# A change to a kernel

A Trainium2 kernel in Tile for eight cores. Each change is traced through the code before it is run; then its result is given, and at the end why.

## The inputs

From the reference program:

~~~python
kernel_name = 'mk_vit_tower_d1_tok_img768_r4_74b49c'
~~~

The reference program's inputs, by name, type and shape, before any split over the cores:

~~~text
x: bfloat16 [64, 3, 224, 224]
L0_tok_w_proj: bfloat16 [768, 192]
L0_tok_b_proj: bfloat16 [192]
L0_tok_ln_gamma: bfloat16 [192]
L0_tok_ln_beta: bfloat16 [192]
L0_attn_w_qkv: bfloat16 [192, 576]
L0_attn_w_proj: bfloat16 [192, 192]
L0_attn_b_proj: bfloat16 [192]
L0_ffn_w1: bfloat16 [12, 192]
L0_ffn_w2: bfloat16 [3072, 12]
L0_ffn_w_mfc: bfloat16 [3072, 192]
L0_ffn_w_proj: bfloat16 [192, 3072]
~~~

## The kernel

This version passes the check below.

~~~python
import concourse.bass as bass
from concourse import mybir
from concourse.kernels.custom_comms.operand import get_peer_info
from concourse.libnrt import PhysicalAddress, logical_to_physical_core_id
F32 = mybir.dt.float32
BF = mybir.dt.bfloat16
HF = mybir.dt.float16
I16 = mybir.dt.int16
U32 = mybir.dt.uint32
A = mybir.AluOpType
AF = mybir.ActivationFunctionType
AX = mybir.AxisListType
PSUM = bass.MemoryType.PSUM
NG = 2
NB = 4
TT = 7
GT = TT * 128
E = 192
NF = 24
NJ = 6
EPS = 1e-5
NTOK = 196.0
KTOP = 768.0
ITERS = 5
TH = 7
TD = 4
def input_shard_spec():
    return {"x": (("core_a", "core_b", "hbm"), None, None, None)}
def kernel(tc, ins, outs):
    nc = tc.nc
    out = outs[0]
    x = ins["x"]
    V, S, G, P = nc.vector, nc.scalar, nc.gpsimd, nc.tensor
    with (
        tc.sbuf_pool(name="const", bufs=1) as cp,
        tc.sbuf_pool(name="grp", bufs=2) as gp,
        tc.sbuf_pool(name="wrk", bufs=3) as wp,
        tc.psum_pool(name="acc", bufs=2) as pa,
        tc.psum_pool(name="rot", bufs=4) as ps,
        tc.psum_pool(name="sel", bufs=1) as pk,
        tc.tile_pool(name="dram", bufs=1, space=bass.MemoryType.DRAM) as dp,
    ):
        cnt = [0]
        def small(dt=F32):
            cnt[0] += 1
            return ps.tile([128, 512 if dt == F32 else 1024], dt, tag="rot", name=f"sm{cnt[0]}")
        def side(dt=F32):
            cnt[0] += 1
            return pa.tile([128, 512 if dt == F32 else 1024], dt, tag="acc", name=f"sd{cnt[0]}")
        def tiny(dt=F32, g=0):
            cnt[0] += 1
            return pk.tile([128, 512 if dt == F32 else 1024], dt, tag=f"sel{g}", name=f"tn{cnt[0]}")
        table = dp.tile([3072, 2 * E], BF, name="table")
        XR = cp.tile([128, 3 * 10752], BF, name="XR")
        X = XR[0:112, 0:10752].rearrange("p (c f) -> p c f", c=3)
        Xp = XR[0:112, 10752:21504].rearrange("p (c w f) -> p c w f", c=3, w=14)
        pT = XR[:, 21504:32256].rearrange("p (k t b j) -> p k t b j", k=6, t=TT, b=8)
        wpj = [XR[:, i * 3072:(i + 1) * 3072].rearrange("p (n t) -> p t n", t=NF) for i in range(2)]
        mT = XR[:, 21504:27648].rearrange("p (t k n) -> p t k n", t=NF, k=2)
        wm = XR[:, 27648:32256].rearrange("p (t e) -> p t e", t=NF)
        wtok = cp.tile([128, 6, E], BF, name="wtok")
        gam = cp.tile([128, E], BF, name="gam")
        bet = cp.tile([128, E], BF, name="bet")
        btok = cp.tile([128, E], BF, name="btok")
        bprj = cp.tile([128, E], BF, name="bprj")
        wqkv = cp.tile([128, 2, 576], BF, name="wqkv")
        wpA = cp.tile([128, E], BF, name="wpA")
        wpB = cp.tile([128, E], BF, name="wpB")
        w1n = cp.tile([12, E], BF, name="w1n")
        w2n = cp.tile([128, 288], BF, name="w2n")
        ids = []
        for dt, nm_ in ((BF, "idb"), (HF, "idh"), (F32, "idf")):
            t = cp.tile([128, 128], dt, name=nm_)
            G.memset(t[:], 0.0)
            G.affine_select(out=t[:], in_=t[:], compare_op=A.not_equal, fill=1.0, base=0,
                            pattern=[[-1, 128]], channel_multiplier=1)
            ids.append(t)
        idb, idh, idf = ids
        epst = cp.tile([128, 1], F32, name="epst")
        V.memset(epst[:], EPS)
        scr = cp.tile([128, 1], F32, name="scr")
        S.activation(out=scr[:], in_=epst[:], func=AF.Sqrt)
        for c in range(3):
            for hf in range(2):
                eng = nc.scalar if hf else nc.sync
                eng.dma_start(out=X[hf * 56:(hf + 1) * 56, c, :],
                              in_=x[hf * 4:hf * 4 + 4, c, :, :].rearrange("b (p y) w -> b p (y w)", y=16))
        warm = cp.tile([128, 512], BF, name="warm")
        V.memset(warm[:], 0.0)
        wps = pa.tile([128, 512], F32, tag="acc", name="wps")
        for i in range(15):
            P.matmul(wps[:], lhsT=warm[:, 0:128], rhs=warm[:], start=True, stop=True)
        G.memset(btok[:], 0.0)
        G.memset(bprj[:], 0.0)
        G.memset(wqkv[0:64, 1, :], 0.0)
        nc.scalar.dma_start(out=wtok[:], in_=ins["L0_tok_w_proj"][:].rearrange("(k p) e -> p k e", p=128))
        nc.sync.dma_start(out=btok[0:1, :], in_=ins["L0_tok_b_proj"][:].unsqueeze(0))
        nc.sync.dma_start(out=gam[:], in_=ins["L0_tok_ln_gamma"][:].partition_broadcast(128))
        nc.sync.dma_start(out=bet[:], in_=ins["L0_tok_ln_beta"][:].partition_broadcast(128))
        nc.sync.dma_start(out=wqkv[:, 0, :], in_=ins["L0_attn_w_qkv"][0:128, :])
        nc.sync.dma_start(out=wqkv[64:128, 1, :], in_=ins["L0_attn_w_qkv"][128:192, :])
        nc.sync.dma_start(out=wpA[:], in_=ins["L0_attn_w_proj"][0:128, :])
        for hh in range(2):
            nc.sync.dma_start(out=wpB[hh * 64:(hh + 1) * 64, :], in_=ins["L0_attn_w_proj"][128:192, :])
        nc.sync.dma_start(out=bprj[0:1, :], in_=ins["L0_attn_b_proj"][:].unsqueeze(0))
        nc.sync.dma_start(out=w1n[:], in_=ins["L0_ffn_w1"][:, :])
        nc.sync.dma_start(out=w2n[:], in_=ins["L0_ffn_w2"][:].rearrange("(n t) j -> n (t j)", t=NF))
        nc.sync.dma_start(out=table[:, 0:E], in_=ins["L0_ffn_w_mfc"][:, :])
        G.memset(pT[:, :, :, :, 28:32].rearrange("p k t b j -> p (k t b) j"), 0.0)
        ones = cp.tile([128, 128], BF, name="ones")
        G.memset(ones[:], 0.0)
        G.memset(ones[0:1, :], 1.0)
        ohf = cp.tile([128, NB], F32, name="ohf")
        G.memset(ohf[:], 1.0)
        G.affine_select(out=ohf[:], in_=ohf[:], compare_op=A.is_ge, fill=0.0, base=0,
                        pattern=[[-32, NB]], channel_multiplier=1)
        G.affine_select(out=ohf[:], in_=ohf[:], compare_op=A.is_ge, fill=0.0, base=27,
                        pattern=[[32, NB]], channel_multiplier=-1)
        oh = cp.tile([128, NB], HF, name="oh")
        V.tensor_copy(oh[:], ohf[:])
        xTs, yAs, yBs, sxs, pls = [], [], [], [], []
        for g in range(NG):
            t = cp.tile([128, 2, GT], HF, name=f"xT{g}")
            G.memset(t[0:64, 1, :], 0.0)
            xTs.append(t)
            t = cp.tile([128, GT], BF, name=f"yA{g}")
            G.memset(t[:], 0.0)
            yAs.append(t)
            t = cp.tile([128, GT], BF, name=f"yB{g}")
            G.memset(t[:], 0.0)
            yBs.append(t)
            t = cp.tile([128, 2, NB], HF, name=f"sx{g}")
            G.memset(t[:], 0.0)
            sxs.append(t)
            t = cp.tile([128, 2, NB], F32, name=f"pl{g}")
            G.memset(t[:], 0.0)
            pls.append(t)
        wmts = []
        for i in range(4):
            t = cp.tile([128, 4, 128], BF, name=f"wmt{i}")
            wmts.append(t)
        w1T = cp.tile([128, 2, 8, 12], F32, name="w1T")
        G.memset(w1T[:], 0.0)
        w2b = cp.tile([96, 3, 128], F32, name="w2b")
        wpT = cp.tile([128, NF, E], BF, name="wpT")
        def prep_small():
            t = tiny(BF)
            P.transpose(out=t[:, 0:12], in_=w1n[:, 0:128], identity=idb[0:12, 0:12])
            P.transpose(out=t[:, 12:24], in_=w1n[:, 64:192], identity=idb[0:12, 0:12])
            V.tensor_copy(w1T[:, 0, :, :], t[:, 0:12].unsqueeze(1).broadcast_to([128, 8, 12]))
            V.tensor_copy(w1T[64:128, 1, :, :], t[64:128, 12:24].unsqueeze(1).broadcast_to([64, 8, 12]))
            t = tiny(BF)
            for q in range(3):
                P.transpose(out=t[0:96, q * 128:(q + 1) * 128], in_=w2n[:, q * 96:(q + 1) * 96], identity=idb[:])
            S.copy(w2b[:], t[0:96, 0:384].rearrange("p (q n) -> p q n", q=3))
        def prep_wp():
            for i in range(6):
                t = side(BF)
                for u in range(4):
                    for k in range(2):
                        P.transpose(out=t[:, u * E + k * 64:u * E + k * 64 + 128], in_=wpj[k][:, 4 * i + u, :],
                                    identity=idb[:])
                S.copy(wpT[:, 4 * i:4 * i + 4, :], t[:, 0:768].rearrange("p (t e) -> p t e", t=4))
                if i % 3 == 2:
                    a, b = 4 * i - 8, 4 * i + 4
                    nc.sync.dma_start(out=table[:, E:2 * E].rearrange("(n t) e -> n t e", t=NF)[:, a:b, :],
                                      in_=wpT[:, a:b, :])
                yield
        def prep_mT():
            for i in range(6):
                t = side(BF)
                for u in range(4):
                    for k in range(2):
                        P.transpose(out=t[:, (2 * u + k) * 128:(2 * u + k + 1) * 128],
                                    in_=wm[:, 4 * i + u, k * 64:k * 64 + 128], identity=idb[:])
                eng = V.tensor_copy if i % 2 else S.copy
                eng(mT[:, 4 * i:4 * i + 4, :, :].rearrange("p t k n -> p (t k n)"), t[:])
                yield
        def rstd_of(mv, n, tag):
            sd = wp.tile([128, n], F32, tag=tag + "sd", name=tag + "sd")
            S.activation(out=sd[:], in_=mv[:, :, 1], func=AF.Sqrt, bias=epst[:])
            rs = wp.tile([128, n], F32, tag=tag + "rs", name=tag + "rs")
            V.reciprocal(rs[:], sd[:])
            nm = wp.tile([128, n], F32, tag=tag + "nm", name=tag + "nm")
            V.scalar_tensor_tensor(out=nm[:], in0=mv[:, :, 0], scalar=-1.0, in1=rs[:], op0=A.mult, op1=A.mult)
            return rs, nm
        def stats(src, mv, k):
            st = wp.tile([128, 6], F32, tag="bst", name="bst")
            V.bn_stats(out=st[:], in_=src)
            V.bn_aggr(out=mv[:, k, :], in_=st[:])
        def patches():
            for c in range(3):
                V.tensor_copy(Xp[:, c, :, :].rearrange("p w (y x) -> p w y x", x=16),
                              X[:, c, :].rearrange("p (y w x) -> p w y x", y=16, w=14))
                for h in range(2):
                    k = c * 2 + h
                    for w in range(2):
                        t = small(BF)
                        for t7 in range(TT):
                            P.transpose(out=t[:, t7 * 112:(t7 + 1) * 112],
                                        in_=Xp[:, c, w * 7 + t7, h * 128:(h + 1) * 128], identity=idb[0:112, 0:112])
                        eng = V.tensor_copy if (2 * k + w) % 3 == 0 else S.copy
                        eng(pT[:, k, :, :, w:28:2],
                            t[:, 0:784].rearrange("p (t b j) -> p t b j", t=TT, b=8))
                        wps = side()
                        P.matmul(wps[0:112, :], lhsT=idb[0:112, 0:112], rhs=X[:, c, 0:512], start=True, stop=True)
                        yield
        def tok(g, h, alloc):
            for u in range(4):
                tl = [t for t in (2 * u, 2 * u + 1) if t < TT]
                n = len(tl)
                z = alloc()
                for i, t in enumerate(tl):
                    zo = z[:, i * E:(i + 1) * E]
                    for k in range(6):
                        P.matmul(zo, lhsT=pT[:, k, t, 4 * g:4 * g + 4, :].rearrange("p b j -> p (b j)"),
                                 rhs=wtok[:, k, :], start=(k == 0), stop=False)
                    P.matmul(zo, lhsT=ones[:], rhs=btok[:], start=False, stop=True)
                mv = wp.tile([128, n, 2], F32, tag=f"mvz{n}", name="mvz")
                for i in range(n):
                    stats(z[:, i * E:(i + 1) * E], mv, i)
                rs, nm = rstd_of(mv, n, f"z{n}")
                hu = h[:, 2 * u:2 * u + n, :]
                for i in range(n):
                    S.activation(out=h[:, 2 * u + i, :], in_=z[:, i * E:(i + 1) * E], func=AF.Identity,
                                 scale=rs[:, i:i + 1], bias=nm[:, i:i + 1])
                eng = G if g else V
                eng.tensor_tensor(out=hu, in0=hu, in1=gam[:].unsqueeze(1).broadcast_to([128, n, E]), op=A.mult)
                eng.tensor_tensor(out=hu, in0=hu, in1=bet[:].unsqueeze(1).broadcast_to([128, n, E]), op=A.add)
                yield
        def norm_T(g, src, xn, xT, alloc):
            for t0, n in ((0, 4), (4, 3)):
                mv = wp.tile([128, n, 2], F32, tag=f"mvn{n}", name="mvn")
                for i in range(n):
                    stats(src[:, t0 + i, :], mv, i)
                rs, nm = rstd_of(mv, n, f"n{n}")
                tp = alloc(HF)
                for i in range(n):
                    if i % 2:
                        S.activation(out=xn[:, t0 + i, :], in_=src[:, t0 + i, :], func=AF.Identity,
                                     scale=rs[:, i:i + 1], bias=nm[:, i:i + 1])
                    else:
                        V.tensor_scalar(out=xn[:, t0 + i, :], in0=src[:, t0 + i, :], scalar1=rs[:, i:i + 1],
                                        scalar2=nm[:, i:i + 1], op0=A.mult, op1=A.add)
                    P.transpose(out=tp[:, i * 128:(i + 1) * 128], in_=xn[:, t0 + i, 0:128], identity=idh[:])
                    P.transpose(out=tp[:, 512 + i * 128:512 + (i + 1) * 128], in_=xn[:, t0 + i, 64:192],
                                identity=idh[:])
                c0, c1 = t0 * 128, (t0 + n) * 128
                S.copy(xT[:, 0, c0:c1], tp[:, 0:n * 128])
                (S.copy if g else V.tensor_copy)(xT[64:128, 1, c0:c1], tp[64:128, 512:512 + n * 128])
                yield
        def toks(xT, kb, b0, nb):
            return xT[:, kb, :].rearrange("p (t b j) -> p t b j", t=TT, b=NB)[:, :, b0:b0 + nb, 0:28]
        def sums(xn, dst, sc, alloc):
            sp = alloc()
            for b, (c0, c1) in enumerate(((0, 128), (64, 192))):
                for t in range(TT):
                    P.matmul(sp[0:c1 - c0, b * NB:(b + 1) * NB], lhsT=xn[:, t, c0:c1], rhs=oh[:],
                             start=(t == 0), stop=(t == TT - 1))
            V.tensor_scalar(out=dst[:, 0, :], in0=sp[:, 0:NB], scalar1=sc, scalar2=None, op0=A.mult)
            V.tensor_scalar(out=dst[64:128, 1, :], in0=sp[64:128, NB:2 * NB], scalar1=sc, scalar2=None, op0=A.mult)
        def attn(g, h, h2, xn, xT):
            def asums():
                sx = sxs[g]
                sums(xn, sx, 1.0, small)
                sqk = small()
                for qk in range(2):
                    for kb in range(2):
                        P.matmul(sqk[:, qk * 6:qk * 6 + 4], lhsT=wqkv[:, kb, qk * E:qk * E + 128], rhs=sx[:, kb, :],
                                 start=(kb == 0), stop=(kb == 1))
                for qk in range(2):
                    for pr in range(2):
                        for kb in range(2):
                            P.matmul(sqk[pr * 64:(pr + 1) * 64, qk * 6 + 4:qk * 6 + 6],
                                     lhsT=wqkv[:, kb, qk * E + 128:(qk + 1) * E], rhs=sx[:, kb, 2 * pr:2 * pr + 2],
                                     start=(kb == 0), stop=(kb == 1))
                ssum = wp.tile([128, 2, 6], F32, tag="ssum", name="ssum")
                V.tensor_copy(ssum[:], sqk[:, 0:12].rearrange("p (a i) -> p a i", a=2))
                ssp = wp.tile([128, 6], F32, tag="ssp", name="ssp")
                V.tensor_tensor(out=ssp[:], in0=ssum[:, 0, :], in1=ssum[:, 1, :], op=A.mult)
                return ssp
            def im(ap, i):
                return ap.rearrange("p (t b j) -> p t b j", t=TT, b=2)[:, :, i, :]
            def mm(pr):
                cnt[0] += 1
                qkv = [small() for _ in range(3)]
                for m in (1, 0, 2):
                    for kb in range(2):
                        if pr < 2:
                            P.matmul(qkv[m][:, 0:392], lhsT=wqkv[:, kb, m * E:m * E + 128], rhs=toks(xT, kb, 2 * pr, 2),
                                     start=(kb == 0), stop=(kb == 1))
                        else:
                            for p2 in range(2):
                                P.matmul(qkv[m][p2 * 64:(p2 + 1) * 64, 0:392], lhsT=wqkv[:, kb, m * E + 128:(m + 1) * E],
                                         rhs=toks(xT, kb, 2 * p2, 2), start=(kb == 0), stop=(kb == 1))
                return [t[:, 0:392] for t in qkv]
            def ew1(pr, q, k, v):
                base = 2 * pr
                k2 = wp.tile([128, 392], BF, tag="k2", name="k2")
                jk = wp.tile([128, 392], BF, tag="jk", name="jk")
                for i in range(2):
                    S.activation(out=im(k2[:], i), in_=im(k, i), func=AF.Square,
                                 accum_out=ssq[:, 1, base + i:base + i + 1])
                for i in range(2):
                    S.activation(out=im(jk[:], i), in_=im(q, i), func=AF.Square,
                                 accum_out=ssq[:, 0, base + i:base + i + 1])
                y1 = wp.tile([128, 392], BF, tag="y1", name="y1")
                V.tensor_tensor(out=y1[:], in0=q, in1=k2[:], op=A.mult)
                return y1
            def ew2(pr, v, y1):
                base = 2 * pr
                sl = slice(base, base + 2)
                pp = wp.tile([128, 2, 2], F32, tag="pp", name="pp")
                S.activation(out=pp[:], in_=ssq[:, :, sl], func=AF.Sqrt)
                t1 = wp.tile([128, 2], F32, tag="t1", name="t1")
                V.scalar_tensor_tensor(out=t1[:], in0=pp[:, 0, :], scalar=NTOK, in1=pp[:, 1, :], op0=A.mult, op1=A.mult)
                V.tensor_tensor(out=t1[:], in0=t1[:], in1=ssp[:, sl], op=A.add)
                V.tensor_tensor(out=t1[:], in0=t1[:], in1=pp[:, 1, :], op=A.mult)
                sc = wp.tile([128, 2], F32, tag="sc", name="sc")
                V.reciprocal(sc[:], t1[:])
                vs = wp.tile([128, 392], BF, tag="vs", name="vs")
                for i in range(2):
                    S.activation(out=im(vs[:], i), in_=im(v, i), func=AF.Copy, scale=sc[:, i:i + 1])
                v4 = vs[:].rearrange("p (t b j) -> p t b j", t=TT, b=2)
                y4 = y1[:].rearrange("p (t b j) -> p t b j", t=TT, b=2)
                for p2 in range(2):
                    if pr < 2 and p2:
                        continue
                    r = slice(0, 128) if pr < 2 else slice(p2 * 64, (p2 + 1) * 64)
                    b0 = 2 * pr if pr < 2 else 2 * p2
                    dst = (yA if pr < 2 else yB)[r, :].rearrange("p (t b j) -> p t b j", t=TT, b=NB)
                    V.tensor_tensor(out=dst[:, :, b0:b0 + 2, 0:28], in0=v4[r], in1=y4[r], op=A.mult)
            yA, yB = yAs[g], yBs[g]
            ssq = wp.tile([128, 2, 6], F32, tag="ssq", name="ssq")
            a0 = mm(0)
            yield
            y0 = ew1(0, *a0)
            yield
            a1 = mm(1)
            yield
            ssp = asums()
            yield
            y1_ = ew1(1, *a1)
            yield
            ew2(0, a0[2], y0)
            yield
            a2 = mm(2)
            yield
            ew2(1, a1[2], y1_)
            yield
            y2_ = ew1(2, *a2)
            yield
            ew2(2, a2[2], y2_)
            yield
            for u in range(4):
                tl = [t for t in (2 * u, 2 * u + 1) if t < TT]
                n = len(tl)
                z = small()
                for i, t in enumerate(tl):
                    zo = z[:, i * E:(i + 1) * E]
                    P.matmul(zo, lhsT=yA[:, t * 128:(t + 1) * 128], rhs=wpA[:], start=True, stop=False)
                    P.matmul(zo, lhsT=yB[:, t * 128:(t + 1) * 128], rhs=wpB[:], start=False, stop=False)
                    if u % 2:
                        P.matmul(zo, lhsT=idh[:], rhs=h[:, t, :], start=False, stop=False)
                    P.matmul(zo, lhsT=ones[:], rhs=bprj[:], start=False, stop=True)
                zv = z[:, 0:n * E].rearrange("p (t e) -> p t e", t=n)
                if u % 2:
                    S.copy(h2[:, 2 * u:2 * u + n, :], zv)
                else:
                    V.tensor_tensor(out=h2[:, 2 * u:2 * u + n, :], in0=zv, in1=h[:, 2 * u:2 * u + n, :], op=A.add)
                yield
        def topk(g, xn, idxl, NI, mkf):
            pl = pls[g]
            sums(xn, pl, 1.0 / NTOK, lambda: tiny(g=g))
            yield
            rp = tiny(g=g)
            for b in range(2):
                P.matmul(rp[0:96, 0:NB], lhsT=w1T[:, b, :, :].rearrange("p c j -> p (c j)"), rhs=pl[:, b, :],
                         start=(b == 0), stop=(b == 1))
            rl = wp.tile([96, 8, NB], F32, tag=f"rl{g}", name="rl", bufs=2)
            V.scalar_tensor_tensor(out=rl[:], in0=rp[0:96, 0:NB].unsqueeze(1).broadcast_to([96, 8, NB]), scalar=0.0,
                                   in1=kmask[:], op0=A.max, op1=A.mult)
            yield
            cps = tiny(g=g)
            for q in range(3):
                P.matmul(cps[q * 32:(q + 1) * 32, 0:128], lhsT=rl[:].rearrange("p c b -> p (c b)"), rhs=w2b[:, q, :],
                         start=True, stop=True)
            s12 = wp.tile([96, 2], F32, tag=f"s12{g}", name="s12", bufs=2)
            jka = wp.tile([96, 128], BF, tag=f"jka{g}", name="jka", bufs=2)
            S.activation(out=jka[:], in_=cps[0:96, 0:128], func=AF.Copy, accum_out=s12[:, 0:1])
            S.activation(out=jka[:], in_=cps[0:96, 0:128], func=AF.Square, accum_out=s12[:, 1:2])
            ck = wp.tile([96, 128], F32, tag=f"ck{g}", name="ck", bufs=2)
            V.tensor_tensor(out=ck[:], in0=cps[0:96, 0:128], in1=tbi[:], op=A.add)
            yield
            mo = tiny(g=g)
            P.matmul(mo[0:96, 0:2], lhsT=bonesf[:], rhs=s12[:], start=True, stop=True)
            yield
            mu = wp.tile([96, 2], F32, tag=f"mu{g}", name="mu", bufs=2)
            V.tensor_scalar(out=mu[:], in0=mo[0:96, 0:2], scalar1=1.0 / 3072, scalar2=None, op0=A.mult)
            mq = wp.tile([96, 1], F32, tag=f"mq{g}", name="mq", bufs=2)
            V.scalar_tensor_tensor(out=mq[:], in0=mu[:, 0:1], scalar=-1.0, in1=mu[:, 0:1], op0=A.mult, op1=A.mult)
            vr = wp.tile([96, 1], F32, tag=f"vr{g}", name="vr", bufs=2)
            V.scalar_tensor_tensor(out=vr[:], in0=mu[:, 1:2], scalar=1.00001, in1=mq[:], op0=A.mult, op1=A.add)
            sd = wp.tile([96, 1], F32, tag=f"tsd{g}", name="tsd", bufs=2)
            S.activation(out=sd[:], in_=vr[:], func=AF.Sqrt, bias=tiny_eps[:])
            lo = wp.tile([96, 1], F32, tag=f"lo{g}", name="lo", bufs=2)
            V.scalar_tensor_tensor(out=lo[:], in0=sd[:], scalar=-0.5777, in1=mu[:, 0:1], op0=A.mult, op1=A.add)
            th = wp.tile([96, TH], F32, tag=f"th{g}", name="th", bufs=2)
            V.scalar_tensor_tensor(out=th[:], in0=cks[:, 0, :], scalar=sd[:], in1=lo[:].broadcast_to([96, TH]),
                                   op0=A.mult, op1=A.add)
            ks = wp.tile([96, ITERS, TH], F32, tag=f"ks{g}", name="ks", bufs=2)
            V.tensor_scalar(out=ks[:], in0=cks[:], scalar1=sd[:], scalar2=None, op0=A.mult)
            jnk = wp.tile([96, 128], BF, tag=f"jnk{g}", name="jnk", bufs=2)
            step = None
            for it in range(ITERS):
                last = it == ITERS - 1
                cn = wp.tile([96, TH], BF, tag=f"cn{g}", name="cn", bufs=2)
                for k in range(TD, TH):
                    with nc.allow_low_precision(reason="integers up to 128 are exact in bf16"):
                        S.activation(out=jka[:], in_=ck[:], func=AF.Sign, scale=-1.0, bias=th[:, k:k + 1],
                                     accum_out=cn[:, k:k + 1])
                for k in range(TD):
                    V.tensor_scalar(out=jnk[:], in0=ck[:], scalar1=th[:, k:k + 1], scalar2=0.0, op0=A.is_ge, op1=A.add,
                                    accum_out=cn[:, k:k + 1])
                cs = tiny(g=g)
                P.matmul(cs[0:96, 0:TD], lhsT=bones[:].rearrange("p t b -> p (t b)"), rhs=cn[:, 0:TD],
                         start=True, stop=True)
                P.matmul(cs[0:96, TD:TH], lhsT=nbones[:], rhs=cn[:, TD:TH], start=True, stop=True)
                if step is not None:
                    lo2 = wp.tile([96, 1], F32, tag=f"lo{g}", name="lo", bufs=2)
                    V.scalar_tensor_tensor(out=lo2[:], in0=ks[:, it - 1, 0:1], scalar=step[:], in1=lo[:],
                                           op0=A.mult, op1=A.add)
                    lo = lo2
                if not last:
                    bs = wp.tile([96, TH], F32, tag=f"bs{g}", name="bs", bufs=2)
                    V.tensor_scalar(out=bs[:], in0=ks[:, it + 1, :], scalar1=lo[:], scalar2=None, op0=A.add)
                yield
                ix = wp.tile([96, 1], F32, tag=f"ix{g}", name="ix", bufs=2)
                jn2 = wp.tile([96, TH], F32, tag=f"jn2{g}", name="jn2", bufs=2)
                V.scalar_tensor_tensor(out=jn2[:], in0=cs[0:96, 0:TH], scalar=1.0, in1=kth[:], op0=A.mult, op1=A.is_ge,
                                       accum_out=ix[:])
                if not last:
                    th = wp.tile([96, TH], F32, tag=f"th{g}", name="th", bufs=2)
                    V.scalar_tensor_tensor(out=th[:], in0=ks[:, it, 0:1].broadcast_to([96, TH]), scalar=ix[:], in1=bs[:],
                                           op0=A.mult, op1=A.add)
                else:
                    lo2 = wp.tile([96, 1], F32, tag=f"lo{g}", name="lo", bufs=2)
                    V.scalar_tensor_tensor(out=lo2[:], in0=ks[:, it, 0:1], scalar=ix[:], in1=lo[:], op0=A.mult, op1=A.add)
                    lo = lo2
                step = ix
            mk = wp.tile([96, 128], BF, tag=f"mk{g}", name="mk", bufs=2)
            V.tensor_scalar(out=mk[:], in0=ck[:], scalar1=lo[:], scalar2=None, op0=A.is_ge)
            mp = tiny(g=g)
            P.matmul(mp[:, 0:100], lhsT=mk[:], rhs=crh[:], start=True, stop=True)
            rk = mp[:, 128:224]
            P.matmul(rk, lhsT=mk[:], rhs=tri[:], start=True, stop=False)
            rc = wp.tile([128, NB], BF, tag=f"rc{g}", name="rc", bufs=2)
            V.tensor_copy(rc[:], mp[:, 96:100])
            P.matmul(rk, lhsT=lst[:], rhs=rc[:].unsqueeze(1).broadcast_to([128, NF, NB]), start=False, stop=True)
            mkT = wp.tile([128, 96], BF, tag=f"mkT{g}", name="mkT", bufs=2)
            S.copy(mkT[:], mp[:, 0:96])
            yield
            if mkf is not None:
                V.scalar_tensor_tensor(out=mkf[:], in0=rk, scalar=KTOP - 0.5, in1=mkT[:], op0=A.is_lt, op1=A.mult)
            p1 = wp.tile([128, NF, NI], I16, tag=f"p1{NI}", name="p1", bufs=1)
            V.scalar_tensor_tensor(out=p1[:], in0=rk.rearrange("p (t b) -> p t b", b=NB)[:, :, 0:NI], scalar=32.0,
                                   in1=mkT[:].rearrange("p (t b) -> p t b", b=NB)[:, :, 0:NI], op0=A.add, op1=A.mult)
            ai = wp.tile([128, NF * NI, 2], I16, tag=f"ai{NI}", name="ai", bufs=1)
            V.tensor_scalar(out=ai[:], in0=p1[:].rearrange("p t b -> p (t b)").unsqueeze(2).broadcast_to([128, NF * NI, 2]),
                            scalar1=31, scalar2=None, op0=A.bitwise_and)
            bi = wp.tile([128, NF, NI], I16, tag=f"bi{NI}", name="bi", bufs=1)
            V.tensor_scalar(out=bi[:], in0=p1[:], scalar1=5, scalar2=None, op0=A.logical_shift_right)
            lp = tiny(g=g)
            H = NF // 2
            for hf in range(2):
                Boh = wp.tile([128, H, 24, NI], HF, tag=f"Boh{hf}{NI}", name="Boh", bufs=1)
                Aoh = wp.tile([128, H * NI, 32], HF, tag=f"Aoh{hf}{NI}", name="Aoh", bufs=1)
                V.tensor_tensor(out=Boh[:], in0=bi[:, hf * H:(hf + 1) * H, :].unsqueeze(2).broadcast_to([128, H, 24, NI]),
                                in1=ioB[:, :, 0:NI].unsqueeze(1).broadcast_to([128, H, 24, NI]), op=A.is_equal)
                V.tensor_tensor(out=Boh[:], in0=Boh[:],
                                in1=fid[:, hf * H:(hf + 1) * H, 0:NI].unsqueeze(2).broadcast_to([128, H, 24, NI]), op=A.mult)
                V.tensor_tensor(out=Aoh[:].rearrange("p i (a d) -> p i a d", d=2),
                                in0=ai[:, hf * H * NI:(hf + 1) * H * NI, :].unsqueeze(2).broadcast_to([128, H * NI, 16, 2]),
                                in1=ioA[:].rearrange("p (a d) -> p a d", d=2).unsqueeze(1).broadcast_to([128, H * NI, 16, 2]),
                                op=A.is_equal)
                for t in range(H):
                    P.matmul(lp[0:32 * NI, 0:24 * NI], lhsT=Aoh[:, NI * t:NI * t + NI, :].rearrange("p i a -> p (i a)"),
                             rhs=Boh[:, t, :, :].rearrange("p b i -> p (b i)"), start=(hf == 0 and t == 0),
                             stop=(hf == 1 and t == H - 1))
            yield
            lv = lp[:, 0:24 * NI].rearrange("p (q j i) -> p q j i", q=4, j=NJ)
            for i in range(NI):
                for q in range(4):
                    src = lv[i * 32:(i + 1) * 32, q, :, i]
                    dst = idxl[q * 32:(q + 1) * 32, i, :]
                    V.tensor_scalar(out=dst, in0=src, scalar1=1536.0, scalar2=None, op0=A.add)
            yield
        def gather(idxl, imgs):
            n = len(imgs)
            for j in range(NJ):
                gt = gp.tile([128, n, 2 * E], BF, tag=f"G{n}", name="G", bufs=14 if n == 2 else NJ)
                for i, b in enumerate(imgs):
                    G.indirect_dma_start(out=gt[:, i, :], out_offset=None, in_=table[:, :],
                                         in_offset=bass.IndirectOffsetOnAxis(ap=idxl[:, b, j:j + 1], axis=0))
                yield gt
        def place(imgs):
            if len(imgs) == 2:
                return [(c, c % 2, 4 * (c // 2) + u, u // 2, u % 2) for u in range(4) for c in range(4)
                        if 4 * (c // 2) + u < TT]
            return [(c, 0, 2 * c + u, 0, u) for u in range(2) for c in range(4) if 2 * c + u < TT]
        def ffn_init(imgs, h2, acc=None):
            if acc is None:
                acc = [pa.tile([128, 512], F32, tag="acc", name=f"acc{k}") for k in range(len(imgs))]
            for c, i, t7, k, u in place(imgs):
                P.matmul(acc[k][c * 32:(c + 1) * 32, u * E:(u + 1) * E], lhsT=idh[:, imgs[i] * 32:(imgs[i] + 1) * 32],
                         rhs=h2[:, t7, :], start=(u == 0), stop=False, skip_group_check=True, tile_position=(0, c * 32))
            return acc
        def ffn_proj(imgs, acc, hid, ws, last):
            for c, i, t7, k, u in place(imgs):
                P.matmul(acc[k][c * 32:c * 32 + 28, u * E:(u + 1) * E], lhsT=hid[:, i, t7 * 28:(t7 + 1) * 28], rhs=ws[i],
                         start=False, stop=last, skip_group_check=True, tile_position=(0, c * 32))
        def ffn_out(imgs, acc, O):
            if len(imgs) == 1:
                V.tensor_copy(O[:, 0:E], acc[0][:, 0:E])
                S.copy(O[0:96, E:2 * E], acc[0][0:96, E:2 * E])
            else:
                V.tensor_copy(O[:, 0:2 * E], acc[0][:, 0:2 * E])
                S.copy(O[0:64, 2 * E:4 * E], acc[1][0:64, 0:2 * E])
                S.copy(O[64:128, 2 * E:3 * E], acc[1][64:128, 0:E])
        def sparse_steps(base, imgs, h2, xT, gts, O, done):
            n = len(imgs)
            cell = {}
            def T(j):
                gt = gts[j]
                wmt = wmts[(base + j) % 4]
                t = small(BF)
                for k in range(2):
                    for i in range(n):
                        P.transpose(out=t[:, (n * k + i) * 128:(n * k + i + 1) * 128], in_=gt[:, i, 64 * k:64 * k + 128],
                                    identity=idb[:])
                V.tensor_copy(wmt[:, 0:2 * n, :].rearrange("p k f -> p (k f)"), t[:, 0:n * 256])
            def M(j):
                wmt = wmts[(base + j) % 4]
                hid = cell[j] = wp.tile([128, n, 196], BF, tag=f"hid{n}", name="hid", bufs=5)
                f = small()
                for i in range(n):
                    for kb in range(2):
                        P.matmul(f[:, i * 196:(i + 1) * 196], lhsT=wmt[:, n * kb + i, :],
                                 rhs=toks(xT, kb, imgs[i], 1)[:, :, 0, :], start=(kb == 0), stop=(kb == 1))
                S.activation(out=hid[:].rearrange("p i n -> p (i n)"), in_=f[:, 0:n * 196], func=AF.Relu)
            def R(j):
                if j == 0:
                    cell["acc"] = ffn_init(imgs, h2)
                ffn_proj(imgs, cell["acc"], cell[j], [gts[j][:, i, E:2 * E] for i in range(n)], j == NJ - 1)
                if j == NJ - 1:
                    ffn_out(imgs, cell["acc"], O)
                    done()
            return [(T, M, R, j) for j in range(NJ)]
        def dense_pre(b, xT, hu):
            for t in range(0, NF, 2):
                f = small()
                for u in range(2):
                    for kb in range(2):
                        P.matmul(f[:, u * 196:(u + 1) * 196], lhsT=mT[:, t + u, kb, :], rhs=toks(xT, kb, b, 1)[:, :, 0, :],
                                 start=(kb == 0), stop=(kb == 1))
                S.activation(out=hu[t][0][:, hu[t][1]:hu[t][1] + 2, :], in_=f[:, 0:392].rearrange("p (t n) -> p t n", t=2), func=AF.Relu)
                yield
        def dense_steps(b, h2, hu, mkf, O, bank, done):
            cell = {}
            mk = mkf[:].rearrange("p (t b) -> p t b", b=NB)
            def M(t):
                hid = cell[t] = wp.tile([128, 2, 196], BF, tag="hid2", name="hid", bufs=5)
                for u in range(2):
                    src = hu[t + u][0][:, hu[t + u][1], :]
                    if u:
                        S.activation(out=hid[:, u, :], in_=src, func=AF.Copy, scale=mk[:, t + u, b:b + 1])
                    else:
                        V.tensor_scalar(out=hid[:, u, :], in0=src, scalar1=mk[:, t + u, b:b + 1], scalar2=None, op0=A.mult)
            def R(t):
                if t == 0:
                    cell["acc"] = ffn_init([b], h2, [tiny(g=bank)])
                for u in range(2):
                    ffn_proj([b], cell["acc"], cell[t][:, u:u + 1, :], [wpT[:, t + u, :]], t + u == NF - 1)
                if t == NF - 2:
                    ffn_out([b], cell["acc"], O)
                    done()
            return [(M, R, None, t) for t in range(0, NF, 2)]
        def staged(steps, lags):
            n = (len(steps) + 1) // 2
            for k in range(n + lags[-1]):
                for stage, lag in enumerate(lags):
                    if 0 <= k - lag < n:
                        for i in range(2 * (k - lag), min(2 * (k - lag) + 2, len(steps))):
                            steps[i][stage](steps[i][3])
                    yield
        def urgent(ge):
            while True:
                with tc.high_priority():
                    try:
                        next(ge)
                    except StopIteration:
                        return
                yield
        def merge(gens, plan):
            for c in plan:
                next(gens[c], None)
            for ge in gens.values():
                for _ in ge:
                    pass
        def run(*gens):
            gens = list(gens)
            while gens:
                for ge in list(gens):
                    try:
                        next(ge)
                    except StopIteration:
                        gens.remove(ge)
        recv = XR[0:112, 0:7 * NG * TT * E].rearrange("p (r g f) -> p r g f", r=7, g=NG)
        ov = out[:, :, :].rearrange("(r g i) (q t) e -> (i q) r g (t e)", g=NG, i=NB, t=TT)
        UNITS = (((0, 1), (2, 3)), ((2,), (3,), (0, 1)))
        PLAN = "kpkpkpkpkpppkpppkpppkppskppssskppppppkpssskkgddsssddddsssddddsssddddddddddddsssdd"
        DENSE = ((1, (2,)), (1, (3,)))
        st = []
        for g in range(NG):
            d = dict(h=gp.tile([128, TT, E], HF, tag="h", name="h"), h2=gp.tile([128, TT, E], HF, tag="h2", name="h2"),
                     xn=gp.tile([128, TT, E], HF, tag="xn", name="xn"), xm=gp.tile([128, TT, E], HF, tag="xm", name="xm"),
                     idxl=gp.tile([128, NB, NJ], U32, tag="idxl", name="idxl"),
                     O={u: gp.tile([128, 2 * len(u) * E], BF, tag=f"O{u[0]}", name="O") for u in UNITS[g]})
            st.append(d)
        def front1(g, alloc):
            d = st[g]
            yield from tok(g, d["h"], alloc)
            yield from norm_T(g, d["h"], d["xn"], xTs[g], alloc)
        def front2(g):
            d = st[g]
            yield from attn(g, d["h"], d["h2"], d["xn"], xTs[g])
            yield from norm_T(g, d["h2"], d["xm"], xTs[g], small)
        def phys(arm, r):
            lg = arm.logical - arm.logical % 8 + r
            return PhysicalAddress.from_phys(logical_to_physical_core_id(lg, arm.node_id_4), node_id=arm.node_id_4)
        def pieces(unit):
            n = len(unit)
            w = 2 * n * E
            return [(b, (c * n + i) * 32, c * w, min(w, TT * E - c * w)) for i, b in enumerate(unit) for c in range(4 // n)]
        def deliver(cc, k, g, units, first):
            imgs = sorted(b for u in units for b in u)
            i0, i1 = imgs[0], imgs[-1] + 1
            for arm in tc.SwitchCoreId([mybir.EngineType.Pool, mybir.EngineType.SP], n=512):
                rank = arm.logical % 8
                if rank == 0:
                    if first:
                        cc.wait_entry_barrier(synchronizes=[recv])
                    for u in units:
                        for b, p0, c0, w in pieces(u):
                            nc.sync.dma_start(out=ov[b * 28:(b + 1) * 28, 0, g, c0:c0 + w], in_=st[g]["O"][u][p0:p0 + 28, 0:w])
                    np_ = sum(len(pieces(u)) for u in units)
                    tot = np_ * sum(bin(get_peer_info(phys(arm, r), arm.pa).peer_dma_mask).count("1") for r in range(1, 8))
                    cc.wait_inc(cc.sems[k], tot, acquire=[recv[i0 * 28:i1 * 28, :, g, :]])
                    nc.sync.dma_start(out=ov[i0 * 28:i1 * 28, 1:8, g, :], in_=recv[i0 * 28:i1 * 28, :, g, :])
                else:
                    dst = phys(arm, 0)
                    pi = get_peer_info(arm.pa, dst)
                    for u in units:
                        for b, p0, c0, w in pieces(u):
                            cc.remote_dma(recv[b * 28:(b + 1) * 28, rank - 1, g, c0:c0 + w], st[g]["O"][u][p0:p0 + 28, 0:w],
                                          remote_sem=cc.sems[k], pid=dst.pnc, routing_id=dst.rid,
                                          dma_engine_mask=pi.peer_dma_mask)
        run(patches())
        run(front1(0, small))
        def later(n, ge):
            for _ in range(n):
                yield
            yield from ge
        run(front2(0), later(2, front1(1, side)))
        pb4 = cp.tile([96, NB], F32, name="pb4")
        V.tensor_reduce(out=pb4[:], in_=idf[0:96, 0:96].rearrange("p (t b) -> p b t", b=NB), axis=AX.X, op=A.add)
        bones = cp.tile([96, 24, NB], BF, name="bones")
        G.tensor_copy(bones[:], pb4[:].unsqueeze(1).broadcast_to([96, 24, NB]))
        crh = cp.tile([96, 100], BF, name="crh")
        G.tensor_copy(crh[:, 0:96], idf[0:96, 0:96])
        G.tensor_copy(crh[:, 96:100], pb4[:])
        tri = cp.tile([96, 96], BF, name="tri")
        G.affine_select(out=tri[:], in_=bones[:].rearrange("p t b -> p (t b)"), compare_op=A.is_gt, fill=0.0, base=0,
                        pattern=[[1, 96]], channel_multiplier=-1)
        lst = cp.tile([128, 128], BF, name="lst")
        G.memset(lst[:], 1.0)
        G.affine_select(out=lst[:], in_=lst[:], compare_op=A.is_gt, fill=0.0, base=0,
                        pattern=[[1, 128]], channel_multiplier=-1)
        pc8 = cp.tile([96, 8], F32, name="pc8")
        V.tensor_reduce(out=pc8[:], in_=idf[0:96, 0:96].rearrange("p (c j) -> p c j", j=12), axis=AX.X, op=A.add)
        kmask = cp.tile([96, 8, NB], F32, name="kmask")
        G.tensor_copy(kmask[:], pc8[:].unsqueeze(2).broadcast_to([96, 8, NB]))
        io7 = cp.tile([96, TH], F32, name="io7")
        G.iota(io7[:], pattern=[[1, TH]], base=1, channel_multiplier=0, allow_small_or_imprecise_dtypes=True)
        cks = cp.tile([96, ITERS, TH], F32, name="cks")
        for it in range(ITERS):
            G.tensor_scalar(out=cks[:, it, :], in0=io7[:], scalar1=2.3105 / (TH + 1) ** (it + 1), scalar2=None, op0=A.mult)
        tiny_eps = cp.tile([96, 1], F32, name="tiny_eps")
        G.memset(tiny_eps[:], 1e-36)
        kth = cp.tile([96, TH], F32, name="kth")
        G.memset(kth[:, 0:TD], KTOP - 0.5)
        G.memset(kth[:, TD:TH], KTOP - 0.5 - 1536.0)
        nbones = cp.tile([96, 96], BF, name="nbones")
        G.tensor_scalar(out=nbones[:], in0=bones[:].rearrange("p t b -> p (t b)"), scalar1=-0.5, scalar2=None, op0=A.mult)
        bonesf = cp.tile([96, 96], F32, name="bonesf")
        G.tensor_copy(bonesf[:], bones[:].rearrange("p t b -> p (t b)"))
        tbi = cp.tile([96, 128], F32, name="tbi")
        G.iota(tbi[:], pattern=[[96, 128]], base=0, channel_multiplier=1, allow_small_or_imprecise_dtypes=True)
        G.tensor_scalar(out=tbi[:], in0=tbi[:], scalar1=-1e-25, scalar2=None, op0=A.mult)
        ioA = cp.tile([128, 32], I16, name="ioA")
        G.iota(ioA[:], pattern=[[1, 32]], base=0, channel_multiplier=0)
        ioB = cp.tile([128, 24, NB], I16, name="ioB")
        G.iota(ioB[:], pattern=[[1, 24], [0, NB]], base=1, channel_multiplier=0)
        fid = cp.tile([128, NF, NB], HF, name="fid")
        fidf = cp.tile([128, NF, NB], F32, name="fidf")
        G.iota(fidf[:], pattern=[[1, NF], [0, NB]], base=-1536, channel_multiplier=NF, allow_small_or_imprecise_dtypes=True)
        G.tensor_copy(fid[:], fidf[:])
        prep_small()
        for k in range(2):
            nc.sync.dma_start(out=XR[:, k * 3072:(k + 1) * 3072], in_=ins["L0_ffn_w_proj"][64 * k:64 * k + 128, :])
        nc.sync.dma_start(out=wm[:, :, :], in_=ins["L0_ffn_w_mfc"][:, :].rearrange("(n t) e -> n t e", t=NF))
        mkf = [None, cp.tile([128, 96], F32, name="mkf")]
        run(urgent(topk(0, st[0]["xm"], st[0]["idxl"], 4, mkf[0])), front2(1))
        run(prep_wp())
        run(prep_mT())
        hux = cp.tile([128, 14, 196], BF, name="hux")
        hud = [XR[:, 18816:18816 + 12 * 196].rearrange("p (t n) -> p t n", n=196),
               XR[:, 27648:27648 + 22 * 196].rearrange("p (t n) -> p t n", n=196)]
        hus = {}
        for (g, u), hd, n, x0 in zip(DENSE, hud, (12, 22), (0, 12)):
            hus[g, u] = [(hd, t) if t < n else (hux, t - n + x0) for t in range(NF)]
        with tc.collective(replica_groups=[list(range(8))], shared_outs=[recv], sems=6) as cc:
            sparse = [(g, u) for g in range(NG) for u in UNITS[g] if (g, u) not in DENSE]
            gts = {}
            made = [0]
            def fin(g, u):
                k = made[0]
                made[0] += 1
                deliver(cc, k, g, (u,), k == 0)
            def steps_of(g, u, bank=0):
                O = st[g]["O"][u]
                done = lambda: fin(g, u)
                if (g, u) in DENSE:
                    return dense_steps(u[0], st[g]["h2"], hus[g, u], mkf[g], O, bank, done)
                return sparse_steps(sparse.index((g, u)) * NJ, u, st[g]["h2"], xTs[g], gts.setdefault((g, u), []), O, done)
            def fetch(group):
                for g, u in sparse:
                    if g == group:
                        gts.setdefault((g, u), []).extend(gather(st[g]["idxl"], u))
                return
                yield
            gens = {
                "k": urgent(topk(1, st[1]["xm"], st[1]["idxl"], 2, mkf[1])),
                "p": (None for g, u in DENSE for _ in dense_pre(u[0], xTs[g], hus[g, u])),
                "g": fetch(1),
                "s": staged([x for g, u in sparse for x in steps_of(g, u)], (0, 1, 2)),
                "d": staged([x for n, (g, u) in enumerate(DENSE) for x in steps_of(g, u, n)], (0, 1)),
            }
            run(fetch(0))
            with tc.manual_schedule(engines={mybir.EngineType.PE}):
                merge(gens, PLAN)
~~~

## The check

Each version is built for the chip and then run in the instruction-level simulator with its race detector on. The run must end, and the outputs must be finite and agree with the reference within bounds. A version can fail by a data race, a semaphore race, a deadlock, NaN or inf, wrong values, a read of memory that it has not written, or a refusal by the build. The simulator fills memory that was never written with NaN and refuses most reads of bytes that still belong to an earlier tile. Tile gives a tile its slot at its first write; tiles of one tag take their slots in the order in which the code first writes them, while other ready work may be reordered; a deadlock over slots is found when the kernel is built. The race detector takes semaphore waits and drains, with what follows from them, as order. Queue order serves between TensorE's matmuls and transposes, except in the row-tile case below; on another engine it does not order a compute instruction's write after an earlier compute instruction's read, whatever the distance. It also counts as data races, when nothing orders them, two engines on one PSUM bank and 32-partition quadrant, reads included; two matmuls from different row tiles of one tiling mode into one bank and quadrant; and two Pool instructions in which different Q7 cores both read or both write the same 16 partitions, the cores being counted from each operand's start partition. A wait on an engine's compute instruction covers its earlier compute instructions. Most reads of SBUF or PSUM bytes last written under another tensor's name are refused, padding included.

## Change 1, to the kernel above

~~~diff
--- before.py
+++ after.py
@@ -618,7 +618,7 @@
         recv = XR[0:112, 0:7 * NG * TT * E].rearrange("p (r g f) -> p r g f", r=7, g=NG)
         ov = out[:, :, :].rearrange("(r g i) (q t) e -> (i q) r g (t e)", g=NG, i=NB, t=TT)
         UNITS = (((0, 1), (2, 3)), ((2,), (3,), (0, 1)))
-        PLAN = "kpkpkpkpkpppkpppkpppkppskppssskppppppkpssskkgddsssddddsssddddsssddddddddddddsssdd"
+        PLAN = "kppkppkppkppkpppkppssskpssskpppksssppkppppsssppkgddddsssddddsssdddddddsssddddsssdd"
         DENSE = ((1, (2,)), (1, (3,)))
         st = []
         for g in range(NG):
@@ -720,7 +720,7 @@
             nc.sync.dma_start(out=XR[:, k * 3072:(k + 1) * 3072], in_=ins["L0_ffn_w_proj"][64 * k:64 * k + 128, :])
         nc.sync.dma_start(out=wm[:, :, :], in_=ins["L0_ffn_w_mfc"][:, :].rearrange("(n t) e -> n t e", t=NF))
         mkf = [None, cp.tile([128, 96], F32, name="mkf")]
-        run(urgent(topk(0, st[0]["xm"], st[0]["idxl"], 4, mkf[0])), front2(1))
+        run(topk(0, st[0]["xm"], st[0]["idxl"], 4, mkf[0]), front2(1))
         run(prep_wp())
         run(prep_mT())
         hux = cp.tile([128, 14, 196], BF, name="hux")
~~~

### Trace

1. The diff, hunk by hunk.
 - Hunk 1 replaces `PLAN`. This alters the order in which `merge` advances the generators k (top-k of group 1), p (`dense_pre`), g (`fetch(1)`), s (sparse) and d (dense). It touches the trace order of `idxl` of group 1, `mkf[1]`, banks `sel0`/`sel1`, tags `rot`, `acc`, `hid2`, `G2`, and the PE order under `manual_schedule`.
 - Hunk 2 drops `urgent(...)` around `topk(0, ...)`. No buffer or index changes, only scheduling priority.

2. Hunk 2: does the interleaving change? `urgent` does one `next(ge)` under `tc.high_priority()` and then yields, so `run` alternates with `front2(1)` exactly as before. The trace order and dependencies are the same; only the priority of ready work differs. `tiny(g=0)` belongs to `topk(0)` alone in that stretch, and `rot` tiles are still first written in code order. This closes.

3. Steps per generator. In `staged` the `yield` stands level with `if 0 <= k - lag < n`, so there is one yield per stage.
 - s: 18 steps, n = 9, 11 rounds of 3, so 33 calls.
 - d: 24 steps, n = 12, 13 rounds of 2, so 26 calls.
 - p: 2 × 12 = 24 calls.

4. Does s reach group 1 before g? New letters before g: `ppsss`, `psss`, `ssspp`, `ppppssspp` give 12 s calls, rounds 0 to 3. Round 3 runs T on steps 6 and 7, which are group 0, unit (2,3). Group 1 starts at step 12, round 6, call 19, after g. The list `gts[j]` is filled by then as far as Python goes. This closes.

5. Does d run before p is finished? p letters before g: 2+2+2+2+3+2+1+3+2+4+2 = 25, at least 24. Every `hu` write is traced before the first d. This closes.

6. How far is k at g? Yields of `topk`:
 - 1 after `sums`; 2 after `rl`; 3 after `ck`; 4 after `mo`.
 - 5 to 9, one per trip of `for it in range(ITERS)`.
 - 10 after `S.copy(mkT[:], mp[:, 0:96])`.
 - 11 after the `lp` matmuls.
 - 12 after the loop that writes `dst = idxl[q * 32:(q + 1) * 32, i, :]`.
 So call n runs up to yield n, and the write of `idxl` is in call 12.

7. The k letters before g. The old plan is `kp kp kp kp kppp kppp kppp kpps kppsss kpppppp kpsss k k g`, 13 calls, so `idxl` is written at the twelfth. The new plan is `kpp kpp kpp kpp kppp kppsss kpsss kppp kssspp kppppssspp k g`, 11 calls. After g the rest is `ddddsss...`, with no k at all. The twelfth call happens only in the tail loop `for ge in gens.values()`.

8. What does g read? `fetch(1)` calls `gather(st[g]["idxl"], u)` for unit (0,1), and `G.indirect_dma_start(... ap=idxl[:, b, j:j + 1] ...)` is traced with that tile as offsets. Is there another writer? `idxl=gp.tile([128, NB, NJ], U32, tag="idxl", ...)` is allocated without a memset, and `topk(0)` writes `st[0]["idxl"]`, the other of two tiles. No writer exists before the read. Tile derives dependencies from trace order, so the later `V.tensor_scalar(out=dst, ...)` becomes a write after that read and cannot be moved ahead of it. All 12 group-1 gathers take offsets from unwritten bytes, on every schedule.

9. Does `mkf[1]` suffer the same way? It is written at the start of call 11, before any d. The dense mask is in order, which closes.

10. Bank `sel1`: the second dense unit takes `tiny(g=1)` in d round 6 or later (`ffn_init` in R), while `lp` is still to be read by call 12. The `acc` matmul must wait until `lp` is released by those VectorE reads. They depend only on `lp` and the earlier gathers. The gathers need `G2` slots: 12 + 6 tiles against 14, so four wait for group-0 R steps, of which round 4 (s calls 13 to 15) comes early in the PE order. No cycle is seen, so no deadlock follows from the printed lines.

11. Weighing. The fault met first and on every schedule is the gather of group 1 reading its index tile before anything wrote it; stray offsets into `table` would come only after that. A builder objection to reading a tile with no slot is possible, but it would be the same fault. The forecast is a read of never-written memory.

Verdict before the run: it reads memory that it has not written, or goes out of bounds (chance of passing: 2 in 100).

### Result

The version read memory that it had not written, or went out of bounds.

~~~text
concourse.bass_interp.WorkerFailure: Worker process crashed during simulation: 1 (exit code 1), 2 (exit code 1), 3 (exit code 1), 4 (exit code 1), 5 (exit code 1), 6 (exit code 1), 7 (exit code 1), 8 (exit code 1)
Worker 1 raised RuntimeError: Attempt to read data for sbuf tensor idxl_234 (id: 54) accessed memory that's uninitialized
(The other workers' errors are in this exception's `raised`, and on stderr.)
~~~

## Trying a fix

Steps 6 to 8 found this fault: `idxl_234` is the index tile of group 1, which the gathers of `fetch(1)` read, and the message comes from worker 1 of the eight that failed. A repair must supply the twelfth `k` before `g` in `PLAN`.

~~~diff
--- before.py
+++ after.py
@@ -619,5 +619,5 @@
         ov = out[:, :, :].rearrange("(r g i) (q t) e -> (i q) r g (t e)", g=NG, i=NB, t=TT)
         UNITS = (((0, 1), (2, 3)), ((2,), (3,), (0, 1)))
-        PLAN = "kppkppkppkppkpppkppssskpssskpppksssppkppppsssppkgddddsssddddsssdddddddsssddddsssdd"
+        PLAN = "kppkppkppkppkpppkppssskpssskpppksssppkppppsssppkkgddddsssddddsssdddddddsssddddsssdd"
         DENSE = ((1, (2,)), (1, (3,)))
         st = []
~~~

The twelfth `k` call writes every used column of `idxl` before `fetch(1)` traces its gathers. The remaining risk is slots: `hid2` has 5, and the odd run of seven `d` leaves four dense and two sparse tiles wanted. The next projection in TensorE order reads a tile that already has its slot, and `rot` holds the matmul outputs waiting meanwhile. The 18 `G2` tiles need four releases, all traced before `g`. A pass is likely. Chance of passing: 88 in 100.

The patched version passed the check.

The run confirms the patch with both hunks otherwise kept; the patched version was not run on a chip. Neither hunk was tested alone. The patch cures the fault: call 12 of `topk` is now traced before `g`. It gives up only the place of one `k` in the tail of `merge`. The plan has 25 `p` for 24 steps before `g`, so turning the last of these `p` into `k` would do too.

## Why change 1 failed

The rule, taken from the code and the message: a tile must be written in trace order before most reads of it, a gather's read of its index tile among them. Tile orders a read after a write only when the write is already traced. The passing kernel had 13 k before g, the twelfth of which wrote the tile; that count alone protected the gathers. A chip would be harmed too: the gathers would fetch rows of `table` by whatever bytes lay in SBUF (not run).

The trace in hindsight. The forecast was right, by the true cause. Steps 6 to 8 decided it.

Step 10 is false where the four waiting `G2` tiles are tied to "round 4 (s calls 13 to 15)". With lags `(0, 1, 2)`, R of steps 0 to 3 runs in rounds 2 and 3, s calls 7 to 12, all traced before g.

Step 10's open doubt, a cycle over slots, is settled by the message: it comes from the simulation, and a deadlock over slots would have been found earlier, at the build. The patched version also keeps hunk 2 and passes, so dropping `urgent` does no harm to the check beside the new plan.

To carry over. When a change edits a string that interleaves generators, count the `next` calls each producer needs to reach its write, and compare that with the letters before the first consumer.
